# A change to a kernel

A Trainium2 kernel in raw Bass for eight cores. Each change is traced through the code before it is run; then its result is given, and at the end why.

## The inputs

From the reference program:

~~~python
kernel_name = 'mk_decoder_preln_d1_seqx_r4_9e0da5'
~~~

The reference program's inputs, by name, type and shape, before any split over the cores:

~~~text
x: float32 [32, 128, 256]
ctx_1024: float32 [32, 128, 256]
L0_attn_time_decay: float32 [256]
L0_attn_time_first: float32 [256]
L0_attn_time_mix_k: float32 [1, 1, 256]
L0_attn_time_mix_v: float32 [1, 1, 256]
L0_attn_time_mix_r: float32 [1, 1, 256]
L0_attn_W_key: float32 [256, 256]
L0_attn_W_value: float32 [256, 256]
L0_attn_W_receptance: float32 [256, 256]
L0_attn_W_output: float32 [256, 256]
L0_xattn_Wi: float32 [256, 256]
L0_xattn_bi: float32 [256]
L0_xattn_Wg: float32 [256, 256]
L0_xattn_bg: float32 [256]
L0_xattn_A: float32 [256, 256]
L0_xattn_Bm: float32 [256, 256]
L0_xattn_Wo: float32 [256, 256]
L0_xattn_bo: float32 [256]
L0_xattn_decay: float32 [1, 16, 1]
L0_ffn_w_gate: float32 [1024, 256]
L0_ffn_w_up: float32 [1024, 256]
L0_ffn_w_down: float32 [256, 1024]
~~~

## The kernel

This version passes the check below. Parts that the changes do not touch are left out, as marked.

~~~python
from collections import namedtuple
from contextlib import ExitStack
import concourse.bass as bass
from concourse import mybir
F32 = mybir.dt.float32
F16 = mybir.dt.float16
BF16 = mybir.dt.bfloat16
ALU = mybir.AluOpType
ACT = mybir.ActivationFunctionType
AX = mybir.AxisListType
CORES = 8
BATCH, T, D = 32, 128, 256
# ... lines 13 to 15 left out
H = D // P
# ... lines 17 to 26 left out
RATIO_MAX = 2.0 ** 64
PRE_SCALE = 64.0
STEPS = [32, 32, 32, 32]
NCH = len(STEPS)
SMAX = max(STEPS)
TOKMAX = SMAX * B
Chunk = namedtuple("Chunk", "c p steps n first end seg set")
def make_chunks():
    out, t, seen = [], 0, {}
    for c, s in enumerate(STEPS):
        k = seen.get(s, 0)
        seen[s] = k + 1
        out.append(Chunk(c, c % 2, s, s * B, t, t + s, s + 1, (s, k % 2)))
        t += s
    return out
CHUNKS = make_chunks()
# ... lines 43 to 60 stand in the diff
def ring_done(g):
    return 1 + RING_READY + sum(at <= g for at in RING_STEPS)
COLS = ["decay_rate", "first", "mix_k", "mix_v", "mix_r", "bi", "bg", "retain"]
def wait(eng, sem, value):
    if value > 0:
        eng.wait_ge(sem, value)
def run(step, start, pre, post, late, once, end):
    for piece, *part in start:
        piece(*part)
    for g in range(T):
        if step is not None:
            step(CHUNKS[[s.end > g for s in CHUNKS].index(True)], g)
        for at, piece, *part in once:
            if at == g:
                piece(*part)
        for s in CHUNKS[:-1]:
            for at, piece, *part in (late if s.c == NCH - 2 else post):
                if s.end + at == g:
                    piece(s, *part)
        for s in CHUNKS[1:]:
# ... lines 81 to 87 left out
def weight_pieces(piece, at, which=pieces(0, 1, 2)):
    assert len(at) == len(which)
    return [(g, piece, *mj) for g, mj in zip(at, which)]
SUM_START = pieces(0)
SUM_SCALAR = pieces(1, part=slice(0, 4)) + pieces(2, part=slice(0, 7))
SUM_VECTOR = pieces(1, part=slice(4, 8)) + pieces(2, part=slice(7, 8))
def decoder_layer(nc, x_d, ctx_d, cols_d, wk_d, wv_d, wr_d, wo_d, wi_d, wg_d, a_d, bm_d, wx_d,
                  bo_d, gate_d, up_d, down_d, out_d):
    with ExitStack() as ctx:
# ... lines 97 to 113 left out
        wk, wv, wr, wo, wi, wg, wx = (sb(n, [P, H, D]) for n in ("wk", "wv", "wr", "wo", "wi", "wg", "wx"))
# ... lines 115 to 126 left out
        warm = sb("warm", [P, WARM_N], F16)
        nhalf, eps = sb("nhalf", [P, 1]), sb("eps", [P, 1])
        magic, magic16, nmagic16 = (sb(n, [P, 1]) for n in ("magic", "magic16", "nmagic16"))
        wdec, nfirst, bgh = sb("wdec", [P, H]), sb("nfirst", [P, H]), sb("bgh", [P, H])
# ... lines 131 to 134 left out
        dec_seg = {n: sb(f"dec_seg{n}", [P, H, B, n + 1]) for n in sorted(set(STEPS))}
        kseg, vseg, oseg, aseg, bseg, bvseg, pseg, qseg = (
            {s: seg_tile(n, s) for s in SETS}
            for n in ("kseg", "vseg", "oseg", "aseg", "bseg", "bvseg", "pseg", "qseg"))
        taur1 = step_tile("taur1", FIRST.set)
        dif = [{s: step_tile(f"dif{i}", s) for s in SETS} for i in range(3)]
# ... lines 141 to 143 left out
        ret_dec = {n: sb(f"ret_dec{n}", [P, H, B, n + 1]) for n in sorted(set(STEPS))}
# ... lines 145 to 151 left out
        xk_now, xkT = (sb(n, [P, H, FIRST.n]) for n in ("xk_now", "xkT"))
# ... lines 153 to 168 left out
        ld_w = {n: sem(f"ld_{n}") for n in ("wk", "wv", "wr", "wo", "wi", "wg", "a", "bm", "wx")}
        ld_ffn = sems("ld_gate", "ld_up", "ld_down")
        zeroed, s_const, s_ident16, s_exp_w, s_cols, s_wdec, s_seg = sems(
            "zeroed", "s_const", "s_ident16", "s_exp_w", "s_cols", "s_wdec", "s_seg")
# ... lines 173 to 184 left out
        s_dif = sems("s_dif_decay", "s_dif_key", "s_dif_bonus")
        s_kvr = sems("s_k", "s_v", "s_r")
        s_o, s_exp, s_q, s_p, s_bv, carried_o = sems("s_o", "s_exp", "s_q", "s_p", "s_bv", "carried_o")
        carried_q, carried_p, carried_r = sems("carried_q", "carried_p", "carried_r")
        s_fq, s_den, s_rec, s_fp, s_num, s_numg, s_y = sems("s_fq", "s_den", "s_rec", "s_fp", "s_num", "s_numg", "s_y")
        pe_att, s_x2, s_x2bo, pe_xn2T = sems("pe_att", "s_x2", "s_x2bo", "pe_xn2T")
        s_csq, s_retr, s_ret, pe_inp, s_inp, pe_gate, s_tau, s_ginp = sems(
            "s_csq", "s_retr", "s_ret", "pe_inp", "s_inp", "pe_gate", "s_tau", "s_ginp")
        s_hi, s_lo, pe_rec, s_state = sems("s_hi", "s_lo", "pe_rec", "s_state")
        s_ring = sem("s_ring")
        s_taur1, s_silu = sems("s_taur1", "s_silu")
        pe_wx, s_x3, s_am3, s_amc, s_ramc, s_qs, s_xqm, pe_xqT, s_xqT = sems(
            "pe_wx", "s_x3", "s_am3", "s_amc", "s_ramc", "s_qs", "s_xqm", "pe_xqT", "s_xqT")
        pe_gu, s_th, s_eg, s_h, s_amh, s_amax, s_hmax, s_rmax, s_qh = sems(
            "pe_gu", "s_th", "s_eg", "s_h", "s_amh", "s_amax", "s_hmax", "s_rmax", "s_qh")
# ... lines 200 to 206 stand in the diff
            return t[:].rearrange("p h b t -> p (h b t)")
        def by_tb(t):
            return t.rearrange("p h b t -> p h t b")
        def tokens(t, s):
            return t[:, :, 0:s.n].rearrange("p h (t b) -> p h t b", b=B)
        def halves(ps, s):
            return ps[:, 0:H * s.n].rearrange("p (h n) -> p h n", h=H)
        def kvr_bank(s, i):
            return (ps_x, ps_f, ps_gu[0])[i] if s.c == 0 else ps_a
        def triples(first, n):
            a = first % RING * B * H * 3
            return ps_ring[:, a:a + n * B * H * 3].rearrange("p (b h i) -> p b h i", h=H, i=3)
        def spare_bank(g):
            return ps_rec[1 - CHUNKS[[s.end > g for s in CHUNKS].index(True)].p]
        def hidden_bank(s, u):
            return (*ps_gu, ps_a, ps_x)[u] if s is LAST else ps_gu[u % 2]
        def as_hbt(ps, s):
            return ps[:, 0:H * s.n].rearrange("p (h t b) -> p h b t", h=H, t=s.steps)
        def recs(chunks):
            return (len(REC_PARTS) - 1) * (chunks - 1) + 1 if chunks else 0
        def difference(eng, s, m):
            wait(eng, s_o, s.c + 1)
            before, now = hb(oseg[s.set][:, :, :, 0:s.steps]), hb(oseg[s.set][:, :, :, 1:s.seg])
            k = hb(kseg[s.set][:, :, :, 1:s.seg])
            a, b = ((before, now), (k, now), (before, k))[m]
            eng.tensor_tensor(hb(dif[m][s.set][:]), a, b, ALU.subtract).then_inc(s_dif[m], 1)
        def numerator(eng, s):
            wait(eng, s_fp, s.c + 1)
            eng.tensor_tensor(hb(num[s.set][:]), hb(fp[s.set][:]), hb(vseg[s.set][:, :, :, 1:s.seg]),
                               ALU.add).then_inc(s_num, 1)
        def weighted(eng, s):
            eng.tensor_tensor(hb(bvseg[s.set][:, :, :, 1:s.seg]), hb(bseg[s.set][:, :, :, 1:s.seg]),
                              hb(vseg[s.set][:, :, :, 1:s.seg]), ALU.mult).then_inc(s_bv, 1)
        def quotient(eng, s):
            wait(eng, s_numg, s.c + 1)
            wait(eng, s_rec, recs(s.c + 1))
            eng.tensor_tensor(tokens(yT[s.p], s), by_tb(numg[s.set][:]), by_tb(rec[s.set][:]),
                               ALU.mult).then_inc(s_y, 1)
        def normalise(eng, s, k, src, dst):
            n = s.n
            wait(eng, s_rs[k], s.c + 1)
            eng.tensor_scalar(dst, src, mv[k][s.p][0:n, 0:1], rs[k][s.p][0:n, 0:1], ALU.subtract, ALU.mult)\
                .then_inc(s_xn[k], 1)
        def norm1(eng, s):
            normalise(eng, s, 0, xin[0:s.n, s.c, :], xn1[s.p][0:s.n])
        def norm2(eng, s):
            normalise(eng, s, 1, x2[s.p][0:s.n], xn2[s.p][0:s.n])
        def gated_inp(eng, s):
            wait(eng, s_tau, s.c + 1)
            w = slice(0, s.n)
            eng.tensor_tensor(ginp[s.p][:, :, w], tau[s.p][:, :, w], inp[s.p][:, :, w], ALU.mult).then_inc(s_ginp, 1)
        def centre3(eng, s):
            wait(eng, s_mv[2], s.c + 1)
            eng.tensor_scalar(xc3[s.p][0:s.n], x3[s.p][0:s.n], mv[2][s.p][0:s.n, 0:1], None, ALU.subtract)\
                .then_inc(s_xn[2], 1)
        block = ctx.enter_context(nc.Block())
        @block.sync
        def _(sp):
            def load_x(s):
                sp.dma_start(xin[0:s.n, s.c, :], x_d[s.first * B:s.end * B]).then_inc(ld_x[s.c], 16)
            def weight(name, t, src):
# ... lines 268 to 275 stand in the diff
            weight("a", a32, a_d)
            weight("bm", ab, bm_d)
            sp.dma_start(bo[:], bo_d).then_inc(ld_bo, 16)
            weight("wi", wi, wi_d)
            weight("wg", wg, wg_d)
            for m, src in enumerate((gate_d, up_d, down_d)):
                sp.dma_start(w_in[:, m, :], src).then_inc(ld_ffn[m], 16)
            weight("wx", wx, wx_d)
            for s in CHUNKS[2:]:
                load_x(s)
            for s in CHUNKS:
                sp.wait_ge(s_out, s.c + 1)
                sp.dma_start(out_d[s.first * B:s.end * B], ot[s.p][0:s.n, :]).then_inc(stored[s.c], 16)
            for s in CHUNKS:
                sp.wait_ge(stored[s.c], 16)
        @block.gpsimd
        def _(pool):
# ... lines 293 to 299 left out
            first = CHUNKS[0].set
# ... lines 301 to 306 left out
            for k in SETS:
                pool.memset(aseg[k][:, :, :, 0:1], 0.0)
            pool.wait_ge(zeroed, 1)
            pool.affine_select(out=ident[:], in_=ident[:], compare_op=ALU.not_equal, fill=1.0, base=0,
                               pattern=[[-1, P]], channel_multiplier=1).then_inc(s_const, 1)
            pool.wait_ge(s_const, 1)
            pool.tensor_scalar(ident16[:], ident[:], 1.0, 0.0, ALU.mult, ALU.add).then_inc(s_ident16, 1)
            def on_pool(piece):
                return lambda s, *part: piece(pool, s, *part)
            def denominator(s):
                wait(pool, s_fq, s.c + 1)
                pool.tensor_scalar(hb(den[s.set][:]), hb(fq[s.set][:]), 2.0, 2.0, ALU.mult, ALU.add).then_inc(s_den, 1)
            def rstd(s, k):
                n = s.n
                wait(pool, s_mv[k], s.c + 1)
                pool.tensor_tensor(ve[k][s.p][0:n], mv[k][s.p][0:n, 1:2], eps[0:n], ALU.add).then_inc(s_ve[k], 1)
                wait(pool, s_ve[k], s.c + 1)
                pool.tensor_tensor(rs[k][s.p][0:n], ve[k][s.p][0:n], nhalf[0:n], ALU.pow).then_inc(s_rs[k], 1)
            def gate_scales(s):
# ... lines 326 to 329 left out
                pool.tensor_scalar(sgh[p][0:n], amc[p][0:n], w_127[0:n, 0:1], 2.0 if s is LAST else 1.0, ALU.mult,
                                   ALU.mult).then_inc(s_sgh, 1)
                wait(pool, s_sgh, s.c + 1)
                pool.tensor_scalar(hsc[p][0:n], amc[p][0:n], w_127[0:n, 1:2],
                                   1.0 if s is LAST else sgh[p][0:n, 0:1], ALU.mult, ALU.mult).then_inc(s_hsc, 1)
            def down_scale(s):
# ... lines 336 to 340 left out
            def mix_weights_r(now):
                if now:
                    pool.wait_ge(ld_small, 16)
                    pool.wait_ge(ld_w["wr"], 16)
# ... lines 345 to 347 left out
                for h in range(H):
                    share = cols[:, 4, h:h + 1] if now else unmix[:, 2, h:h + 1]
                    last = pool.tensor_scalar(dst[:, h], wr[:, h], share, 0.0, ALU.mult, ALU.add)
                last.then_inc(done, 1)
            def carry(s, t_from, t_to, ready, done):
# ... lines 353 to 355 left out
                pool.tensor_copy(hb(t_to[CHUNKS[s.c + 1].set][:, :, :, 0:1]),
                                 hb(t_from[s.set][:, :, :, s.steps:s.seg])).then_inc(done, 1)
            def weigh(s):
                wait(pool, s_exp, 3 * s.c + 2)
                wait(pool, s_kvr[1], s.c + 1)
                weighted(pool, s)
            def gate_y(s):
                wait(pool, s_taur1, s.c + 1)
                wait(pool, s_num, s.c + 1)
                pool.tensor_tensor(hb(numg[s.set][:]), hb(taur1[:]), hb(num[s.set][:]), ALU.mult).then_inc(s_numg, 1)
            def residual_bias(s):
# ... lines 367 to 369 left out
                pool.tensor_tensor(x2bo[0:s.n, s.c], x2[s.p][0:s.n], bo[0:s.n], ALU.add).then_inc(s_x2bo, 1)
            def ternary(m, j):
                pool.wait_ge(s_wclip, WPIECES * m + j + 1)
                w = slice(j * WP, (j + 1) * WP)
                pool.tensor_scalar(w_q[:, m, w], w_in[:, m, w], -MAGIC, 1.0, ALU.add, ALU.mult).then_inc(s_wq, 1)
            run(None, start=[
                (rstd, FIRST, 0), (mix_weights_r, True), (mix_weights_r, False), (rstd, SECOND, 0),
                (numerator, pool, FIRST), (gate_y, FIRST),
                (carry, FIRST, oseg, kseg, s_o, carried_o), (carry, FIRST, qseg, bseg, s_q, carried_q),
                (carry, FIRST, pseg, bvseg, s_p, carried_p), (rstd, FIRST, 1),
                (carry, FIRST, rseg, cseg, s_retr, carried_r),
            ], pre=[
                (-49, rstd, 0), (-30, on_pool(difference), 0), (-29, on_pool(difference), 1),
                (-28, on_pool(difference), 2), (-25, weigh), (-25, denominator), (-21, on_pool(numerator)),
                (-18, on_pool(quotient)), (-13, rstd, 1), (-5, carry, pseg, bvseg, s_p, carried_p), (-4, residual_bias),
                (-3, carry, qseg, bseg, s_q, carried_q), (-3, carry, oseg, kseg, s_o, carried_o),
# ... lines 386 to 398 stand in the diff
            def step(s, g):
                k = g - s.first
                wait(act, pe_rec, g + 1)
                if g == 0 or g in RING_STEPS:
                    act.wait_ge(s_ring, ring_done(g))
                if g == T - 1:
                    state = states[s.p][:, :, k * B:(k + 1) * B]
                else:
                    state = triples(g + 1, 1)[:, :, :, 2].rearrange("p b h -> p h b")
                act.activation(state, halves(ps_rec[s.p], s)[:, :, k * B:(k + 1) * B], ACT.Tanh,
                               scale=1.0 / PRE_SCALE).then_inc(s_state, 1)
            def mix_weights_now(i):
                act.wait_ge(ld_w[("wk", "wv")[i]], 16)
                for h in range(H):
                    last = act.activation(w_now[i][:, h], (wk, wv)[i][:, h], ACT.Copy, scale=cols[:, 2 + i, h:h + 1])
                last.then_inc(s_w_now[i], 1)
            def denominator(s):
                wait(act, s_fq, s.c + 1)
                act.activation(den[s.set][:], fq[s.set][:], ACT.Copy, scale=2.0, bias=2.0).then_inc(s_den, 1)
            def square_ctx(s):
                if s.c == 0:
                    act.wait_ge(ld_ctx, 16)
                act.activation(hb(cseg[s.set][:, :, :, 1:s.seg]), hb(cin[:, :, :, s.first:s.end]), ACT.Square)\
                    .then_inc(s_csq, 1)
            def evac_norm(s):
                wait(act, pe_xnT, s.c + 1)
                if s is FIRST:
                    act.activation(xnT[:, 0, B:B + s.end * B], halves(ps_a, s)[:, 0], ACT.Copy).then_inc(s_xnT_half, 1)
                    act.activation(xnT[:, 1, B:B + s.end * B], halves(ps_a, s)[:, 1], ACT.Copy).then_inc(s_xnT, 1)
                    return
                act.activation(xnT[:, :, B + s.first * B:B + s.end * B], halves(ps_a, s), ACT.Copy)\
                    .then_inc(s_xnT, 1)
            def evac_k(s):
                wait(act, pe_kvr[0], s.c + 1)
                act.activation(kseg[s.set][:, :, :, 1:s.seg], as_hbt(kvr_bank(s, 0), s), ACT.Copy).then_inc(s_kvr[0], 1)
            def evac_v(s):
                wait(act, pe_kvr[1], s.c + 1)
                act.activation(vseg[s.set][:, :, :, 1:s.seg], as_hbt(kvr_bank(s, 1), s), ACT.Copy).then_inc(s_kvr[1], 1)
            def evac_r(s):
                wait(act, pe_kvr[2], s.c + 1)
                act.activation(taur[s.set][:], as_hbt(kvr_bank(s, 2), s), ACT.Tanh, scale=0.5).then_inc(s_kvr[2], 1)
            def one_more(s):
# ... lines 441 to 449 stand in the diff
                last.then_inc(s_exp, 1)
            def exp_key(s):
                wait(act, s_dif[1], s.c + 1)
                act.activation(hb(bseg[s.set][:, :, :, 1:s.seg]), hb(dif[1][s.set][:]), ACT.Exp).then_inc(s_exp, 1)
            def exp_bonus(s):
                wait(act, s_dif[2], s.c + 1)
                for h in range(H):
                    last = act.activation(ratio[s.set][:, h], dif[2][s.set][:, h], ACT.Exp, bias=nfirst[:, h:h + 1])
                last.then_inc(s_exp, 1)
            def evac_inp(s):
                wait(act, pe_inp, s.c + 1)
                for h in range(H):
                    last = act.activation(inp[s.p][:, h, 0:s.n], halves(ps_x, s)[:, h], ACT.Identity,
                                          bias=cols[:, 5, h:h + 1])
                last.then_inc(s_inp, 1)
# ... lines 465 to 470 left out
            def weight_sum(m, j):
                act.wait_ge(ld_ffn[m], 16)
                k = (SUM_START + SUM_SCALAR).index((m, j))
# ... lines 474 to 489 left out
            def silu_tanh(s, u):
# ... lines 491 to 500 left out
                act.activation(eg_last[:, u], hidden_bank(s, u)[0:s.n, 0:UW], ACT.Silu, scale=sgh[s.p][0:s.n, 0:1])\
                    .then_inc(s_silu, 1)
            def take_silu_table():
                act.activation(idle[:], nhalf[:], ACT.Silu)
            def quantise_h(s, q):
                wait(act, s_qh, s.c + 1)
                wait(act, pe_hqT, HALVES * (s.c - 1) + q + 1)
                w = slice(q * INNER // HALVES, (q + 1) * INNER // HALVES)
                act.activation(hqm[0:s.n, w], hid[0:s.n, w], ACT.Identity, scale=qh[0:s.n, 0:1],
                               bias=magic16[0:s.n, 0:1]).then_inc(s_hq[q], 1)
            def evac_hq(s, q):
                k = NK // HALVES
                wait(act, pe_hqT, HALVES * s.c + q + 1)
                wait(act, pe_dn, s.c)
                act.activation(hqT[:, k * q:k * (q + 1), 0:s.n],
                               ps_gu[q][:, 0:k * s.n].rearrange("p (k n) -> p k n", k=k),
# ... lines 517 to 528 stand in the diff
                (26, silu_tanh, 3),
# ... lines 530 to 536 stand in the diff
        @block.vector
        def _(dve):
            dve.memset(warm[:], 0.0).then_inc(s_warm, 1)
            for n in dec_seg:
                dve.memset(dec_seg[n][:], 0.0)
            dve.memset(ones[:], 1.0).then_inc(s_seg, 1)
            for n in ret_dec:
                dve.memset(ret_dec[n][:], 0.0).then_inc(s_retdec, 1)
            dve.memset(triples(0, RING), 0.0).then_inc(s_ring, 1)
            dve.wait_ge(s_ident16, 1)
            for q in range(2):
                dve.memset(gs_hi[q][:, :, :, 0:1], -1.0)
            def step(s, g):
                if g == 0:
                    return
                q, k = g % 2, g - s.first
                wait(dve, s_state, g)
                dve.scalar_tensor_tensor(out=gs_hi[q][:, :, :, 2],
                                         in0=tau[s.p][:, :, k * B:(k + 1) * B].rearrange("p h b -> p b h"), scalar=1.0,
                                         in1=triples(g, 1)[:, :, :, 2], op0=ALU.add, op1=ALU.mult).then_inc(s_hi, 1)
                wait(dve, s_hi, g)
                dve.tensor_tensor_scan(gs_lo[q].rearrange("p b h i -> p (b h i)"),
                                       triples(g, 1).rearrange("p b h i -> p (b h i)"),
                                       gs_hi[q].rearrange("p b h i -> p (b h i)"), 0.0, ALU.mult, ALU.subtract)\
                    .then_inc(s_lo, 1)
            def fill(j):
                g = GROUP * j
                s = CHUNKS[[s.end > g for s in CHUNKS].index(True)]
# ... lines 565 to 568 left out
                dve.tensor_scalar(triples(g, GROUP)[:, :, :, 1].rearrange("p b h -> p h b"),
                                  tau[s.p][:, :, k:k + GROUP * B], 1.0, None, ALU.add).then_inc(s_ring, 1)
            def keep(first, last):
                s = CHUNKS[[s.end >= first for s in CHUNKS].index(True)]
# ... lines 573 to 576 left out
            def keep_group(j):
                g = GROUP * j
                keep(g + (g in [0] + [s.end for s in CHUNKS]), g + GROUP - 1)
            def constants():
                dve.wait_ge(ld_small, 16)
                dve.wait_ge(s_seg, 1)
# ... lines 583 to 585 left out
                dve.tensor_scalar(wdec[:], wdec[:], -1.0, None, ALU.mult).then_inc(s_wdec, 1)
                dve.wait_ge(s_wdec, 1)
                for n in dec_seg:
                    for h in range(H):
                        dve.tensor_scalar(dec_seg[n][:, h, :, 1:], dec_seg[n][:, h, :, 1:], wdec[:, h:h + 1], None,
                                          ALU.add)
                    last = dve.memset(dec_seg[n][:, :, :, 0:1], NEG)
                last.then_inc(s_seg, 1)
            def retention_decay():
                dve.wait_ge(s_retdec, len(ret_dec))
                for n in ret_dec:
                    for h in range(H):
                        last = dve.tensor_scalar(ret_dec[n][:, h, :, 1:], ret_dec[n][:, h, :, 1:], cols[:, 7, h:h + 1],
                                                 None, ALU.add)
                last.then_inc(s_seg, 1)
            def retention(s):
                wait(dve, s_csq, s.c + 1)
                wait(dve, carried_r, s.c)
                if s.c == 0:
                    dve.wait_ge(s_seg, 3)
                dve.tensor_tensor_scan(flat(rseg[s.set]), flat(ret_dec[s.steps]), flat(cseg[s.set]), 0.0,
                                       ALU.mult, ALU.add).then_inc(s_retr, 1)
            def recurrence_weights(part):
                if part == 0:
                    dve.wait_ge(ld_w["a"], 16)
                    dve.wait_ge(ld_w["bm"], 16)
                    dve.scalar_tensor_tensor(out=ab[:], in0=a32[:], scalar=0.5, in1=ab[:], op0=ALU.mult, op1=ALU.add)\
# ... lines 613 to 620 left out
                else:
                    dve.wait_ge(s_ahi, 1)
                    dve.scalar_tensor_tensor(out=a_lo[:], in0=an[:], scalar=-1.0, in1=a_hi[:], op0=ALU.mult,
                                             op1=ALU.subtract).then_inc(s_alo, 1)
            def weight_sum(m, j):
                dve.wait_ge(ld_ffn[m], 16)
                dve.tensor_reduce(w_sum[:, m, j:j + 1], w_in[:, m, j * WP:(j + 1) * WP], AX.X, ALU.add,
                                  apply_absolute_value=True).then_inc(s_wsum_vector, 1)
            def weight_totals(m0, m1):
                dve.wait_ge(s_wsum, len([m for m, _ in SUM_START + SUM_SCALAR if m < m1]))
                dve.wait_ge(s_wsum_vector, len([m for m, _ in SUM_VECTOR if m < m1]))
                dve.tensor_reduce(w_tot[:, m0:m1], w_sum[:, m0:m1, :], AX.X, ALU.add).then_inc(s_wpart, 1)
            def weight_scales(m0, m1):
# ... lines 634 to 641 left out
                dve.reciprocal(w_rec[:, m0:m1], w_mean[:, m0:m1]).then_inc(s_wscale, 1)
# ... lines 643 to 651 left out
            def on_dve(piece):
                return lambda s: piece(dve, s)
            def stats1(s):
                wait(dve, ld_x[s.c], 16)
                stats(s, 0, xin[0:s.n, s.c, :])
            def unmixed():
                dve.wait_ge(ld_small, 16)
                dve.tensor_scalar(unmix[:], cols[:, 2:5, :], -1.0, 1.0, ALU.mult, ALU.add).then_inc(s_unmix, 1)
            def mix_keys(s):
                dve.wait_ge(s_unmix, 1)
                for h in range(H):
                    dve.wait_ge((s_xnT_half, s_xnT)[h], 1)
                    dve.tensor_scalar(xk_now[:, h], xnT[:, h, B:B + s.n], cols[:, 2, h:h + 1], None, ALU.mult)\
                        .then_inc(s_xk_now, 1)
                    dve.wait_ge(s_xk_now, h + 1)
                    dve.scalar_tensor_tensor(out=xkT[:, h], in0=xnT[:, h, 0:s.n], scalar=unmix[:, 0, h:h + 1],
                                             in1=xk_now[:, h], op0=ALU.mult, op1=ALU.add).then_inc(s_xkT, 1)
            def weigh(s):
                wait(dve, s_exp, 3 * s.c + 2)
                wait(dve, s_kvr[1], s.c + 1)
                weighted(dve, s)
            def mix_weights_before(i):
                dve.wait_ge(s_unmix, 1)
                dve.wait_ge(ld_w[("wk", "wv")[i]], 16)
                for h in range(H):
                    last = dve.tensor_scalar(w_before[i][:, h], (wk, wv)[i][:, h], unmix[:, i, h:h + 1], None, ALU.mult)
# ... lines 678 to 688 stand in the diff
                dve.tensor_tensor_scan(flat(qseg[s.set]), flat(aseg[s.set]), flat(bseg[s.set]), 0.0,
                                       ALU.mult, ALU.add).then_inc(s_q, 1)
            def scan_p(s):
                wait(dve, s_bv, s.c + 1)
                wait(dve, carried_p, s.c)
                dve.tensor_tensor_scan(flat(pseg[s.set]), flat(aseg[s.set]), flat(bvseg[s.set]), 0.0,
                                       ALU.mult, ALU.add).then_inc(s_p, 1)
            def bonus_q(s):
                wait(dve, s_exp, 3 * s.c + 3)
                wait(dve, s_q, s.c + 1)
                dve.scalar_tensor_tensor(out=hb(fq[s.set][:]), in0=hb(ratio[s.set][:]), scalar=RATIO_MAX,
                                         in1=hb(qseg[s.set][:, :, :, 0:s.steps]), op0=ALU.min, op1=ALU.mult)\
                    .then_inc(s_fq, 1)
            def bonus_p(s):
                wait(dve, s_p, s.c + 1)
                dve.scalar_tensor_tensor(out=hb(fp[s.set][:]), in0=hb(ratio[s.set][:]), scalar=RATIO_MAX,
                                         in1=hb(pseg[s.set][:, :, :, 0:s.steps]), op0=ALU.min, op1=ALU.mult)\
                    .then_inc(s_fp, 1)
            def reciprocal(s, j):
                wait(dve, s_den, s.c + 1)
                a, b = REC_PARTS[j:j + 2] if s.c else (REC_PARTS[0], REC_PARTS[-1])
                w = slice(*(H * B * s.steps * i // REC_PARTS[-1] for i in (a, b)))
                dve.reciprocal(flat(rec[s.set])[:, w], flat(den[s.set])[:, w])\
                    .then_inc(s_rec, 1)
            def gate_y(s):
                wait(dve, s_kvr[2], s.c + 1)
                wait(dve, s_num, s.c + 1)
                dve.scalar_tensor_tensor(out=hb(numg[s.set][:]), in0=hb(taur[s.set][:]), scalar=1.0,
                                         in1=hb(num[s.set][:]), op0=ALU.add, op1=ALU.mult).then_inc(s_numg, 1)
            def residual1(s):
                wait(dve, pe_att, s.c + 1)
                wait(dve, s_x2bo, s.c - 1)
                dve.tensor_tensor(x2[s.p][0:s.n], xin[0:s.n, s.c, :], ps_x[0:s.n, 0:D], ALU.add).then_inc(s_x2, 1)
            def stats2(s):
                wait(dve, s_x2, s.c + 1)
                stats(s, 1, x2[s.p][0:s.n])
            def retained(s):
                wait(dve, pe_xn2T, s.c + 1)
                wait(dve, s_retr, s.c + 1)
                dve.tensor_tensor(tokens(ret[s.p], s),
                                  ps_x[:, 0:H * s.n].rearrange("p (h t b) -> p h t b", h=H, b=B),
                                  by_tb(rseg[s.set][:, :, :, 1:s.seg]), ALU.mult).then_inc(s_ret, 1)
            def residual2(s):
                wait(dve, pe_wx, s.c + 1)
                wait(dve, s_x2bo, s.c + 1)
                dve.tensor_tensor(x3[s.p][0:s.n], ps_f[0:s.n, 0:D], x2bo[0:s.n, s.c], ALU.add).then_inc(s_x3, 1)
# ... lines 735 to 741 left out
            def scales3(s):
# ... lines 743 to 748 left out
                dve.reciprocal(ramc[p][0:n], amc[p][0:n]).then_inc(s_ramc, 1)
# ... lines 750 to 752 left out
            def quantise_x(s):
                wait(dve, s_qs, s.c + 1)
                dve.tensor_scalar(xqm[s.p][0:s.n], xc3[s.p][0:s.n], qs[s.p][0:s.n, 0:1], MAGIC16, ALU.mult, ALU.add)\
                    .then_inc(s_xqm, 1)
            def gate_silu(s, u):
                wait(dve, s_th, UNITS * s.c + u + 1)
                wait(dve, s_h, UNITS * s.c + u - 1)
                dve.scalar_tensor_tensor(out=eg[u % 2][0:s.n], in0=th[u % 2][0:s.n], scalar=1.0,
                                         in1=hidden_bank(s, u)[0:s.n, 0:UW], op0=ALU.add, op1=ALU.mult)\
                    .then_inc(s_eg, 1)
            def hidden(s, u):
# ... lines 764 to 772 left out
            def hidden_max(s, u):
# ... lines 774 to 779 left out
            def hidden_scales(s):
# ... lines 781 to 786 left out
                dve.reciprocal(rmax[0:n], hmax[s.p][0:n]).then_inc(s_rmax, 1)
# ... lines 788 to 792 left out
            def residual3(s):
# ... lines 794 to 797 left out
                dve.scalar_tensor_tensor(out=ot[s.p][0:s.n], in0=ps_x[0:s.n, 0:D], scalar=dq[s.p][0:s.n, 0:1],
                                         in1=x3[s.p][0:s.n], op0=ALU.mult, op1=ALU.add).then_inc(s_out, 1)
            def quantise_h1(s):
                q = HALVES - 1
                wait(dve, s_qh, s.c + 1)
                wait(dve, pe_hqT, HALVES * s.c)
                w = slice(q * INNER // HALVES, (q + 1) * INNER // HALVES)
                dve.tensor_scalar(hqm[0:s.n, w], hid[0:s.n, w], qh[0:s.n, 0:1], MAGIC16, ALU.mult, ALU.add)\
                    .then_inc(s_hq[q], 1)
            def evac_hq1(s):
                q, k = HALVES - 1, NK // HALVES
                wait(dve, pe_hqT, HALVES * (s.c + 1))
                wait(dve, pe_dn, s.c)
                dve.tensor_scalar(hqT[:, k * q:k * (q + 1), 0:s.n],
                                  ps_gu[q][:, 0:k * s.n].rearrange("p (k n) -> p k n", k=k), -MAGIC16, None, ALU.add)\
# ... lines 813 to 844 stand in the diff
                + [(s.end, keep, s.end, s.end) for s in CHUNKS[:-1]]
                + weight_pieces(weight_sum, SUM_AT_VECTOR, SUM_VECTOR) + weight_pieces(clip_weights, CLIP_AT), end=[
                (residual2, LAST), (stats3, LAST), (centre3, dve, LAST), (absmax3, LAST), (scales3, LAST),
                (quantise_x, LAST), (hidden_last, LAST, 0), (hidden_last, LAST, 1), (hidden_max, LAST, 0),
                (hidden_last, LAST, 2), (hidden_max, LAST, 1), (hidden_last, LAST, 3), (hidden_max, LAST, 2),
                (hidden_max, LAST, 3),
                (hidden_scales, LAST), (quantise_h1, LAST), (evac_hq1, LAST), (residual3, LAST)])
        @block.tensor
        def _(pe):
            pe.wait_ge(s_warm, 1)
            def keep_warm(n, spare=ps_rec[1], add=False):
                for a in range(0, n, WARM_N):
                    w = min(WARM_N, n - a)
                    pe.matmul(spare[:, 0:w], warm[:, 0:P], warm[:, 0:w], start=not add, stop=True,
                              skip_group_check=add)
# ... lines 860 to 892 left out
            def norm1_T(s):
                wait(pe, s_xn[0], s.c + 1)
                wait(pe, *((s_xnT, 1) if s is SECOND else (s_kvr[2], s.c)))
                transposes(ps_a, xn1[s.p], s).then_inc(pe_xnT, 1)
            def mixed_keys(s, k):
                if k == 0:
                    pe.wait_ge(ld_w["wk"], 16)
                wait(pe, s_xkT, k + 1)
                for m in range(H):
                    last = pe.matmul(halves(kvr_bank(s, 0), s)[:, m], wk[:, k, m * P:(m + 1) * P], xkT[:, k],
# ... lines 903 to 918 left out
            def att_out(s, k):
                if k == 0:
                    if s.c == 0:
                        pe.wait_ge(ld_w["wo"], 16)
# ... lines 923 to 929 left out
            def norm2_T(s):
                wait(pe, s_xn[1], s.c + 1)
                transposes(ps_x, xn2[s.p], s).then_inc(pe_xn2T, 1)
            def inp_mm(s, m):
                if m == 0:
                    if s.c == 0:
                        pe.wait_ge(ld_w["wi"], 16)
# ... lines 937 to 940 left out
            def gate_mm(s, m):
                if m == 0:
                    if s.c == 0:
                        pe.wait_ge(ld_w["wg"], 16)
# ... lines 945 to 948 left out
            def preactivation(s, gated, m):
                if m == 0:
# ... lines 951 to 954 left out
                    else:
                        wait(pe, s_state, CHUNKS[s.c - 1].first)
# ... lines 957 to 960 left out
                if s is FIRST and gated and m == H - 1:
                    last.then_inc(pe_rec, 1)
            def state_out(s, k):
                if k == 0:
                    if s.c == 0:
                        pe.wait_ge(ld_w["wx"], 16)
                    if s is LAST:
# ... lines 968 to 982 left out
            def gate_up(s, u):
# ... lines 984 to 990 left out
                elif s is not LAST:
# ... lines 992 to 998 left out
            def hidden_T(s, q):
# ... lines 1000 to 1005 left out
            def down(s, q):
                if q == 0:
# ... lines 1008 to 1010 left out
                    if s is LAST:
# ... lines 1012 to 1015 left out
                                     start=(k == 0), stop=(k == NK - 1))
                if q == HALVES - 1:
                    last.then_inc(pe_dn, 1)
            pre = [
                (-47, norm1_T),
                (-45, kvr, 0, 0, False), (-44, kvr, 0, 0, True), (-43, kvr, 0, 1, False), (-42, kvr, 0, 1, True),
                (-29, kvr, 1, 0, False), (-28, kvr, 1, 0, True), (-27, kvr, 1, 1, False), (-26, kvr, 1, 1, True),
                (-24, kvr, 2, 0, False), (-23, kvr, 2, 0, True), (-22, kvr, 2, 1, False), (-21, kvr, 2, 1, True),
                (-17, att_out, 0), (-16, att_out, 1), (-11, norm2_T), (-9, inp_mm, 0), (-8, inp_mm, 1),
                (-6, gate_mm, 0), (-5, gate_mm, 1), (-4, preactivation, 0, 0), (-3, preactivation, 0, 1),
                (-2, preactivation, 1, 0), (-1, preactivation, 1, 1),
            ]
            post = [
                (0, state_out, 0), (1, state_out, 1), (10, xq_T), (13, gate_up, 0), (14, gate_up, 1),
                (18, gate_up, 2), (25, gate_up, 3), (34, hidden_T, 0), (34, hidden_T, 1), (39, down, 0),
                (44, down, 1),
# ... lines 1032 to 1039 stand in the diff
            columns = {norm1_T: 4 * H * P, kvr: 4 * H * P, att_out: 4 * D, norm2_T: 4 * H * P, inp_mm: 4 * H * P,
                       gate_mm: 4 * H * P, preactivation: 4 * H * P, state_out: 4 * D, xq_T: H * P,
                       gate_up: 2 * H * UW, weight_total: 4 * P, hidden_T: INNER // HALVES,
                       down: INNER // HALVES // P * D}
            placed = [(s.first + at, columns[piece]) for s in CHUNKS[1:] for at, piece, *_ in pre]
            placed += [(s.end + at, columns[piece]) for s in CHUNKS[:-1]
                       for at, piece, *_ in (late if s.c == NCH - 2 else post)]
            weight_sums = [(14, weight_total, 0, 2), (17, weight_total, 2, 3)]
            placed += [(at, columns[piece]) for at, piece, *_ in weight_sums]
            once = list(weight_sums)
            for g in range(T):
                missing = BUSY - sum(n for at, n in placed if at == g)
                if missing > 0:
                    once.append((g, keep_warm, missing, spare_bank(g),
# ... lines 1054 to 1062 stand in the diff
            ], pre=pre, post=post, late=late, once=once, end=[
                (state_out, LAST, 0), (state_out, LAST, 1), (keep_warm, 12 * WARM_N, ps_rec[0]), (xq_T, LAST),
                (keep_warm, 2 * WARM_N, ps_rec[0]), (gate_up, LAST, 0), (gate_up, LAST, 1), (gate_up, LAST, 2), (gate_up, LAST, 3),
                (keep_warm, 19 * WARM_N, ps_rec[0]), (hidden_T, LAST, 0), (hidden_T, LAST, 1), (keep_warm, 2 * WARM_N, ps_rec[0]),
                (down, LAST, 0), (down, LAST, 1)])
def kernel(**inputs):
    import numpy as np
    import concourse.bacc as bacc
    from concourse.bass_utils import run_bass_kernel_spmd
    get = {k: np.asarray(v) for k, v in inputs.items()}
    a_, x_, f_ = "L0_attn_", "L0_xattn_", "L0_ffn_"
    def half_cols(a):
        return a.reshape(H, P).T
    def by_rows(a):
        return a.T.reshape(-1, P, a.shape[0]).transpose(1, 0, 2)
    cols = [get[a_ + "time_decay"], get[a_ + "time_first"], get[a_ + "time_mix_k"], get[a_ + "time_mix_v"],
            get[a_ + "time_mix_r"], get[x_ + "bi"], get[x_ + "bg"],
            np.repeat(get[x_ + "decay"].reshape(-1), D // get[x_ + "decay"].size)]
    shared = {
        "cols": np.stack([half_cols(c.reshape(-1)) for c in cols], axis=1),
        "wk": by_rows(get[a_ + "W_key"]), "wv": by_rows(get[a_ + "W_value"]),
# ... lines 1084 to 1088 left out
        "down": by_rows(get[f_ + "w_down"]).reshape(P, -1),
# ... lines 1090 to 1099 left out
    names = ["x", "ctx", "cols", "wk", "wv", "wr", "wo", "wi", "wg", "a", "bm", "wx", "bo", "gate", "up", "down"]
# ... lines 1101 to 1106 left out
~~~

## The check

Each version is built for the chip and then run in the instruction-level simulator with its race detector on. The run must end, and the outputs must be finite and agree with the reference within bounds. A version can fail by a data race, a semaphore race, a deadlock, NaN or inf, wrong values, a read of memory that it has not written, or a refusal by the build. The simulator fills memory that was never written with NaN and refuses most reads of bytes that still belong to an earlier tile.

## Change 1, to the kernel above

~~~diff
--- before.py
+++ after.py
@@ -43,18 +43,20 @@
 FIRST, SECOND, LAST = CHUNKS[0], CHUNKS[1], CHUNKS[-1]
 SETS = sorted({s.set for s in CHUNKS})
 SUM_AT = [1, 2, 4, 6, 7, 8, 9, 10, 11, 12, 13]
-SUM_AT_VECTOR = [2, 3, 4, 5, 8]
+SUM_AT_VECTOR = [0, 2, 3, 6, 7]
 ROUND_AT = [17, 18, 19, 20, 21, 22, 23, 24, 26, 27, 29, 30, 31, 32, 33, 34, 36, 38, 39, 40, 42, 45, 52, 54]
-CLIP_AT = [21, 21, 23, 23, 24, 24, 25, 26, 28, 29, 31, 31, 32, 36, 36, 36, 38, 47, 47, 47, 56, 56, 57, 57]
-TERNARY_AT = [22, 23, 24, 25, 26, 27, 28, 29, 30, 31, 32, 33, 40, 41, 42, 43, 45, 50, 51, 52, 57, 58, 59, 60]
+CLIP_AT = [19, 19, 21, 21, 23, 23, 24, 25, 27, 28, 30, 31, 32, 34, 38, 39, 47, 47, 55, 56, 57, 57, 58, 58]
+TERNARY_AT = [20, 21, 22, 23, 24, 25, 26, 27, 29, 30, 32, 33, 37, 38, 41, 42, 50, 51, 56, 57, 58, 59, 60, 61]
 WARM_N = 512
 BUSY = 1400
 RING, GROUP = 16, 8
 GROUPS = T // GROUP
+FILL_AHEAD = [1, 2, 1, 2]
+KEEP_AFTER = [7, 7, 9, 7]
 def fill_step(j):
-    return GROUP * j - 2
+    return GROUP * j - FILL_AHEAD[j % 4]
 def keep_step(j):
-    return GROUP * j + GROUP - 1
+    return GROUP * j + KEEP_AFTER[j % 4]
 RING_READY = 1
 RING_STEPS = sorted([fill_step(j) for j in range(RING_READY, GROUPS)] + [keep_step(j) for j in range(GROUPS)]
                     + [s.end for s in CHUNKS[:-1]])
@@ -200,7 +202,7 @@
         pe_hqT, pe_dn, s_out = sems("pe_hqT", "pe_dn", "s_out")
         HALVES = 2
         s_hq, s_hqT = ([sem(f"{n}{q}") for q in range(HALVES)] for n in ("s_hq", "s_hqT"))
-        REC_PARTS = [0, 1, 2, 5, 8]
+        REC_PARTS = [0, 1, 4, 7, 8]
         def hb(t):
             return t.rearrange("p h b t -> p (h b) t")
         def flat(t):
@@ -268,8 +270,9 @@
                 sp.dma_start(t[:], src).then_inc(ld_w[name], 16)
             load_x(CHUNKS[0])
             sp.dma_start(cols[:], cols_d).then_inc(ld_small, 16)
+            weight("wk", wk, wk_d)
+            load_x(CHUNKS[1])
             weight("wv", wv, wv_d)
-            load_x(CHUNKS[1])
             weight("wr", wr, wr_d)
             sp.dma_start(cin[:], ctx_d).then_inc(ld_ctx, 16)
             weight("wo", wo, wo_d)
@@ -386,13 +389,12 @@
                 (-3, carry, rseg, cseg, s_retr, carried_r),
                 (-3, on_pool(gated_inp)),
             ], post=[(5, on_pool(centre3)), (6, rstd, 2), (9, gate_scales), (32, down_scale)],
-                late=[(5, on_pool(centre3)), (6, rstd, 2), (9, gate_scales), (26, down_scale)],
+                late=[(5, on_pool(centre3)), (6, rstd, 2), (9, gate_scales), (28, down_scale)],
                 once=[(4, residual_bias, FIRST)]
                 + weight_pieces(ternary, TERNARY_AT),
                 end=[(rstd, LAST, 2), (gate_scales, LAST), (down_scale, LAST)])
         @block.scalar
         def _(act):
-            act.dma_start(wk[:], wk_d).then_inc(ld_w["wk"], 16)
             act.wait_ge(ld_small, 16)
             act.activation(wdec[:], cols[:, 0, :], ACT.Exp).then_inc(s_exp_w, 1)
             act.wait_ge(s_ident16, 1)
@@ -441,9 +443,10 @@
                 wait(act, s_kvr[2], s.c + 1)
                 act.activation(taur1[:], taur[s.set][:], ACT.Copy, bias=1.0).then_inc(s_taur1, 1)
             def exp_decay(s):
-                if s.c == 0:
-                    act.wait_ge(s_wdec, 1)
                 wait(act, s_dif[0], s.c + 1)
+                if s is FIRST:
+                    act.activation(hb(aseg[s.set][:, :, :, 1:s.seg]), hb(dif[0][s.set][:]), ACT.Exp).then_inc(s_exp, 1)
+                    return
                 for h in range(H):
                     last = act.activation(aseg[s.set][:, h, :, 1:s.seg], dif[0][s.set][:, h], ACT.Exp,
                                           bias=wdec[:, h:h + 1])
@@ -517,12 +520,13 @@
                                ACT.Identity, bias=nmagic16[:, 0:1]).then_inc(s_hqT[q], 1)
             run(step, start=[
                 (evac_norm, FIRST), (mix_weights_now, 1), (mix_weights_now, 0), (evac_k, FIRST),
-                (exp_decay, FIRST), (exp_key, FIRST), (exp_bonus, FIRST), (evac_v, FIRST), (denominator, FIRST),
-                (evac_norm, SECOND), (evac_r, FIRST), (one_more, FIRST), (square_ctx, FIRST),
-            ] + [(weight_sum, *mj) for mj in SUM_START] + [
+                (exp_key, FIRST), (exp_decay, FIRST), (exp_bonus, FIRST), (evac_v, FIRST), (denominator, FIRST),
+                (evac_r, FIRST), (one_more, FIRST), (square_ctx, FIRST),
+            ] + [(weight_sum, *mj) for mj in SUM_START[:2]] + [(evac_norm, SECOND)]
+                + [(weight_sum, *mj) for mj in SUM_START[2:]] + [
                 (evac_k, SECOND), (evac_inp, FIRST), (evac_gate, FIRST),
             ], pre=[
-                (-47, evac_norm), (-33, evac_k), (-20, square_ctx), (-29, exp_decay), (-28, exp_key), (-27, exp_bonus), (-26, evac_v),
+                (-47, evac_norm), (-33, evac_k), (-30, square_ctx), (-29, exp_decay), (-28, exp_key), (-27, exp_bonus), (-26, evac_v),
                 (-21, evac_r), (-7, evac_inp), (-4, evac_gate),
             ], post=[
                 (9, quantise_x), (11, evac_xq), (14, silu_tanh, 0), (15, silu_tanh, 1), (19, silu_tanh, 2),
@@ -530,7 +534,7 @@
                 (32, quantise_h, 0), (33, quantise_h, 1), (34, evac_hq, 0), (39, evac_hq, 1),
             ], late=[
                 (9, quantise_x), (11, evac_xq), (14, silu_tanh, 0), (15, silu_tanh, 1), (19, silu_tanh, 2),
-                (20, silu_tanh, 3), (26, quantise_h, 0), (27, quantise_h, 1), (28, evac_hq, 0), (29, evac_hq, 1),
+                (20, silu_tanh, 3), (28, quantise_h, 0), (28, quantise_h, 1), (29, evac_hq, 0), (30, evac_hq, 1),
             ], once=weight_pieces(weight_sum, SUM_AT, SUM_SCALAR) + weight_pieces(round_weights, ROUND_AT), end=[
                 (take_silu_table,), (evac_xq, LAST), (silu, LAST, 0), (silu, LAST, 1), (silu, LAST, 2), (silu, LAST, 3),
                 (quantise_h, LAST, 0), (evac_hq, LAST, 0)])
@@ -678,11 +682,18 @@
                 last.then_inc(s_w_before[i], 1)
             def scan_max(s):
                 if s.c == 0:
-                    dve.wait_ge(s_seg, 3)
+                    dve.wait_ge(s_seg, 2)
                 wait(dve, s_kvr[0], s.c + 1)
                 wait(dve, carried_o, s.c)
                 dve.tensor_tensor_scan(flat(oseg[s.set]), flat(dec_seg[s.steps]), flat(kseg[s.set]), 0.0,
                                        ALU.add, ALU.max).then_inc(s_o, 1)
+            def decay_difference(s):
+                wait(dve, s_o, s.c + 1)
+                for h in range(H):
+                    last = dve.scalar_tensor_tensor(out=dif[0][s.set][:, h], in0=oseg[s.set][:, h, :, 0:s.steps],
+                                                    scalar=wdec[:, h:h + 1], in1=oseg[s.set][:, h, :, 1:s.seg],
+                                                    op0=ALU.add, op1=ALU.subtract)
+                last.then_inc(s_dif[0], 1)
             def scan_q(s):
                 wait(dve, s_exp, 3 * s.c + 2)
                 wait(dve, carried_q, s.c)
@@ -813,32 +824,30 @@
                     .then_inc(s_hqT[q], 1)
             run(step, start=[
                 (stats1, FIRST), (unmixed,), (norm1, dve, FIRST), (constants,),
-                (mix_keys, FIRST), (mix_weights_before, 1), (mix_weights_before, 0),
-                (retention_decay,), (stats1, SECOND), (scan_max, FIRST),
-                (difference, dve, FIRST, 0), (difference, dve, FIRST, 1), (difference, dve, FIRST, 2),
-                (norm1, dve, SECOND), (scan_q, FIRST), (bonus_q, FIRST), (weigh, FIRST), (scan_p, FIRST),
-                (bonus_p, FIRST),
-                (reciprocal, FIRST, 0), (quotient, dve, FIRST), (retention, FIRST), (residual1, FIRST),
-                (stats2, FIRST), (norm2, dve, FIRST), (retained, FIRST), (recurrence_weights, 0),
-                (recurrence_weights, 1), (recurrence_weights, 2), (recurrence_weights, 3), (gated_inp, dve, FIRST),
-                (fill, 0),
+                (mix_keys, FIRST), (stats1, SECOND), (mix_weights_before, 1), (mix_weights_before, 0),
+                (scan_max, FIRST), (difference, dve, FIRST, 1), (decay_difference, FIRST), (difference, dve, FIRST, 2),
+                (scan_q, FIRST), (bonus_q, FIRST), (weigh, FIRST), (scan_p, FIRST), (bonus_p, FIRST),
+                (reciprocal, FIRST, 0), (quotient, dve, FIRST), (norm1, dve, SECOND), (retention_decay,),
+                (residual1, FIRST), (stats2, FIRST), (retention, FIRST), (norm2, dve, FIRST), (retained, FIRST),
+                (recurrence_weights, 0), (recurrence_weights, 1), (recurrence_weights, 2), (recurrence_weights, 3),
+                (gated_inp, dve, FIRST), (fill, 0),
             ], pre=[
-                (-50, stats1), (-48, on_dve(norm1)), (-31, scan_max), (-26, scan_q), (-25, bonus_q), (-23, scan_p),
-                (-23, reciprocal, 0), (-22, bonus_p), (-22, reciprocal, 1), (-21, reciprocal, 2),
-                (-20, reciprocal, 3), (-19, gate_y), (-17, retention),
+                (-50, stats1), (-48, on_dve(norm1)), (-31, scan_max), (-28, retention), (-27, scan_q),
+                (-26, bonus_q), (-23, scan_p), (-22, bonus_p), (-22, reciprocal, 0), (-21, reciprocal, 1),
+                (-20, reciprocal, 2), (-19, reciprocal, 3), (-19, gate_y),
                 (-15, residual1), (-14, stats2), (-12, on_dve(norm2)), (-10, retained),
             ], post=[
                 (2, residual2), (3, stats3), (7, absmax3), (8, scales3),
                 (16, gate_silu, 0), (17, hidden, 0), (19, gate_silu, 1), (19, hidden_max, 0), (20, hidden, 1),
-                (21, hidden_max, 1), (21, gate_silu, 2), (22, hidden, 2), (23, hidden_max, 2), (28, gate_silu, 3),
-                (29, hidden, 3), (30, hidden_max, 3), (31, hidden_scales), (46, residual3),
+                (21, hidden_max, 1), (21, gate_silu, 2), (23, hidden, 2), (24, hidden_max, 2), (27, gate_silu, 3),
+                (28, hidden, 3), (29, hidden_max, 3), (30, hidden_scales), (47, residual3),
             ], late=[
                 (2, residual2), (3, stats3), (7, absmax3), (8, scales3),
-                (16, gate_silu, 0), (17, hidden, 0), (17, gate_silu, 1), (18, hidden, 1), (19, hidden_max, 0),
-                (20, hidden_max, 1), (21, gate_silu, 2), (22, hidden, 2), (22, gate_silu, 3), (23, hidden, 3),
-                (23, hidden_max, 2), (24, hidden_max, 3), (25, hidden_scales), (31, residual3),
+                (16, gate_silu, 0), (17, hidden, 0), (18, gate_silu, 1), (19, hidden, 1), (20, hidden_max, 0),
+                (20, hidden_max, 1), (21, gate_silu, 2), (23, hidden, 2), (24, gate_silu, 3), (25, hidden, 3),
+                (26, hidden_max, 2), (26, hidden_max, 3), (27, hidden_scales), (31, residual3),
             ], once=[
-                (8, weight_totals, 0, 2), (15, weight_scales, 0, 2),
+                (9, weight_totals, 0, 2), (15, weight_scales, 0, 2),
                 (15, weight_totals, 2, 3), (19, weight_scales, 2, 3)]
                 + [(fill_step(j), fill, j) for j in range(RING_READY, GROUPS)]
                 + [(keep_step(j), keep_group, j) for j in range(GROUPS)]
@@ -1032,8 +1041,8 @@
             ]
             late = [
                 (0, state_out, 0), (1, state_out, 1), (10, xq_T), (13, gate_up, 0), (14, gate_up, 1),
-                (18, gate_up, 2), (19, gate_up, 3), (27, hidden_T, 0), (28, hidden_T, 1), (29, down, 0),
-                (30, down, 1),
+                (18, gate_up, 2), (19, gate_up, 3), (29, hidden_T, 0), (30, hidden_T, 1), (30, down, 0),
+                (31, down, 1),
             ]
             def all_kvr(s, i):
                 return [(kvr, s, i, m, before) for m in range(H) for before in (False, True)]
@@ -1054,9 +1063,8 @@
                                  any(s.first - 5 <= g < s.first for s in CHUNKS[1:])))
             run(step, start=[(norm1_T, FIRST)]
                 + [(mixed_keys, FIRST, 0), (mixed_keys, FIRST, 1)] + all_kvr(FIRST, 1) + all_kvr(FIRST, 2)
-                + [(norm1_T, SECOND), (keep_warm, 2 * WARM_N)] + all_kvr(SECOND, 0)
-                + [(keep_warm, 4 * WARM_N), (att_out, FIRST, 0), (att_out, FIRST, 1),
-                (keep_warm, 6 * WARM_N), (norm2_T, FIRST), (keep_warm, 2 * WARM_N), (inp_mm, FIRST, 0),
+                + [(keep_warm, 8 * WARM_N), (att_out, FIRST, 0), (att_out, FIRST, 1), (norm1_T, SECOND),
+                (keep_warm, WARM_N)] + all_kvr(SECOND, 0) + [(norm2_T, FIRST), (keep_warm, 2 * WARM_N), (inp_mm, FIRST, 0),
                 (inp_mm, FIRST, 1), (keep_warm, WARM_N), (gate_mm, FIRST, 0), (gate_mm, FIRST, 1),
                 (preactivation, FIRST, 0, 0), (preactivation, FIRST, 0, 1),
                 (preactivation, FIRST, 1, 0), (preactivation, FIRST, 1, 1),
~~~

### Trace

1. The hunks, in order.
 a. `SUM_AT_VECTOR`, `CLIP_AT`, `TERNARY_AT`: slots of weight pieces; `FILL_AHEAD`, `KEEP_AFTER` move `fill`/`keep_group` (`ps_ring`, `s_ring`).
 b. `REC_PARTS` becomes [0,1,4,7,8] (`rec`, `den`, `s_rec`).
 c. `wk` load moves from the ACT queue to SP.
 d. Pool: late `down_scale` 26 to 28.
 e. `exp_decay`: loses the `s_wdec` wait; FIRST has no bias.
 f. ACT order: `exp_key` before `exp_decay`, `evac_norm` SECOND later, `square_ctx` at -30, late quantise/evac moves.
 g. `scan_max` waits `s_seg` 2; new `decay_difference` writes `dif[0]`.
 h. DVE start, pre, post, late and once reordered.
 i. PE late slots; PE start puts `att_out` FIRST before `norm1_T` SECOND.

2. Ring timing. `fill_step`: j=1 gives 6, j=2 gives 15, j=3 gives 22, j=4 gives 31, j=15 gives 118. `keep_step`: j=0 gives 7, j=1 gives 15, j=2 gives 25, j=14 gives 121, j=15 gives 127; all lie below T. Is a fill only one step ahead visible to the scan? At g=31 ACT runs `act.wait_ge(s_ring, ring_done(g))`, whose sum counts `at <= 31` and so includes fill(4). It then increments `s_state` to 32, and DVE step 32 does `wait(dve, s_state, g)`. The RAW is covered across engines. No cycle arises: fill(4) follows DVE step 31, which needs only ACT step 30.

3. Does the late keep at 25 lose states? Group 2 occupies positions 16 to 23; its slots are reused by group 4, whose first state is written by ACT step 31. ACT step 25 already waited for the ring count that includes that keep. Duplicates such as 15 (fill 2 and keep 1) are counted twice and incremented twice. `states` for chunk 0 are finished by keep(3) at 31 and `keep(32, 32)` at 32, as before.

4. Weight pieces. The lists have 5, 24 and 24 entries. Vector sums of m=1 fall at 0, 2, 3, 6 and scalar ones at 1, 2, 4, 6, before totals at 9; PE `weight_total` is at 14 and scales at 15. Each clip follows its round: 17→19, 24→25, 34→39, 54→58. Each ternary follows its clip: 19→20, 39→42, 58→61. m=0 and m=1 are done by 42, before `gate_up` at 45, and m=2 by 61, before `down` at 71. Nothing points backward in time.

5. `REC_PARTS` has four parts still, so `recs(c+1)` is still 4c+1. The bounds are 256·i/8 = 0, 32, 128, 224, 256: complete cover. Pre slots -22 to -19 follow Pool's `denominator` at -25 and precede `quotient` at -18.

6. `wk` on SP: `weight("wk", wk, wk_d)` increments `ld_w["wk"]` by 16 under its own semaphore. The readers `mix_weights_now`, `mix_weights_before` and `mixed_keys` wait for it. SP issues all loads before its first wait.

7. `decay_difference`. Per head it computes (`oseg[0:steps]` + `wdec`) − `oseg[1:seg]`, so the later biasless Exp equals the old exp(before − now + `wdec`). Operands are SBUF, all starting at partition 0, with a `[P,1]` pointer scalar: legal on VectorE. Is `wdec` landed? The Trainium skill's VectorE page says the DRAIN does not make a same-engine read safe, but `constants` runs `dve.wait_ge(s_wdec, 1)` earlier on this queue. `oseg` is covered by `wait(dve, s_o, s.c + 1)`.

8. Removed ACT wait on `s_wdec`. For chunks 1 to 3 ACT reads `wdec` as bias. It has already met `s_dif[0] >= 1`, which DVE raised after its own wait on `s_wdec`; the order is transitive. Could Pool's chunk 1 increment satisfy ACT's first wait instead? Pool needs `s_o >= 2`, which comes from `scan_max` of chunk 1, after `scan_q` FIRST, which waits on ACT's two exponentials. It cannot.

9. `s_exp` order. FIRST now does key, decay, bonus. `scan_q` and `weigh` wait for 2, meaning both; `bonus_q` waits for 3. The swap is harmless. For later chunks ACT is at -29, -28, -27, `scan_q` at -27, `bonus_q` at -26: consistent.

10. `s_seg`. `ones` gives 1, `constants` gives 2, `retention_decay` gives 3. `scan_max` FIRST now precedes `retention_decay`, and a wait of 3 would hang; the new value 2 fits and covers `dec_seg`. `retention` FIRST still waits for 3, after `retention_decay`.

11. Start deadlock check. PE `att_out` FIRST needs the DVE quotient, which needs Pool `gate_y`, which needs ACT `one_more`. ACT reaches that before `evac_norm` SECOND, so it is not blocked on `norm1_T` SECOND. Pool's `rstd` SECOND needs `stats1` SECOND, which DVE runs before `scan_max`. `norm1` SECOND precedes `residual1`. PE `kvr` SECOND needs ACT's evacuation, preceded by two sums needing only a load. `retention` FIRST needs `s_csq`, also issued before that evacuation. No cycle.

12. Banks in the start. `norm1_T` SECOND writes `ps_a` after `s_xnT >= 1`; `att_out` writes `ps_x` after the chain through `evac_k`; `norm2_T` FIRST writes `ps_x` after `s_xn[1]`, behind `residual1`. These are separate banks, or ordered.

13. Earlier `square_ctx` and `retention`. Chunk 2 squares at g=34 into `cseg` set 0, last read by `retention` FIRST in DVE's start; ACT step 0 waits `s_ring` 2, which includes `fill(0)` behind it. Chunk 2's `retention` at 36 waits `carried_r` 2, produced by Pool at 29. Chunk 3's at 68 waits `carried_r` 3, so the carry reading `rseg` set 1 is past, and `retained` of chunk 1 ran on DVE at 22.

14. Gated layer. Late: PE `gate_up` 3 at 19 needs the bank freed by `hidden` 1, now also at 19. DVE's `hidden` 1 needs nothing PE issues after step 19, so PE merely stalls. `hidden_scales` 27, quantise 28, `hidden_T` 29/30, evacuations 29/30, `down` 30/31, `residual3` 31: each consumer follows its producer.

15. `residual3` in post moves from 46 to 47. For chunk 0 that is DVE g=79, reading `ps_x`, while PE `att_out` of chunk 3 is also at 96−17 = 79. Before, PE's recurrence step 79 could have ordered them implicitly. Is there now an explicit wait? The deciding lines of `att_out` are left out; nothing printed shows the wait missing.

16. Forecast. No printed line yields a cycle, a lost increment or an unwritten read. The riskiest new access is `decay_difference` reading `wdec`, closed by `dve.wait_ge(s_wdec, 1)`. The residual doubt is the `ps_x` reuse at g=79, whose wait cannot be seen. The version is expected to pass.

Verdict before the run: it passes the check (chance of passing: 82 in 100).

### Result

The version passed the check. It also gave the right result on a Trainium2 chip.

## Why change 1 passed

A near version deadlocked:

~~~text
DeadlockException: Deadlock detected!
simulate(): machine quiescent with 26 timeline(s) still parked — deadlock:
  core 0 I-122: parked on SemWait { wait: SyncWait { sync_type: semaphore, id: 196, ant_name: Some("s_fp"), wait_mode: sem_ge_imm, wait_value: Some(1), wait_reg: None }, receive_overhead_ns: 35 }
  core 0 I-2086: parked on SemWait { wait: SyncWait { sync_type: semaphore, id: 199, ant_name: Some("s_y"), wait_mode: sem_ge_imm, wait_value: Some(1), wait_reg: None }, receive_overhead_ns: 29 }
[cut]
~~~

From that version to this one:

~~~diff
--- before.py
+++ after.py
@@ -683,5 +683,5 @@
             def scan_max(s):
                 if s.c == 0:
-                    dve.wait_ge(s_seg, 3)
+                    dve.wait_ge(s_seg, 2)
                 wait(dve, s_kvr[0], s.c + 1)
                 wait(dve, carried_o, s.c)
~~~

The riskiest point is DVE's start order. `s_seg` is raised three times there: by the `ones` memset, by the last memset of `constants`, and by `retention_decay`. The change moves `(retention_decay,)` behind `(norm1, dve, SECOND)`, so `(scan_max, FIRST)` now stands ahead of the third increment on the same queue. VectorE's queue is strict FIFO (skill page), so only two counts can exist when `scan_max` waits. `dve.wait_ge(s_seg, 2)` is met. It still covers `dec_seg`, which `constants` finishes with its increment. Apart from the in-place update in `retention_decay`, the printed code reads `ret_dec` only in `retention`, which keeps `dve.wait_ge(s_seg, 3)` and comes after `retention_decay`.

The near version differs only in that value: with 3, DVE stops at `scan_max` and never reaches the instruction that would supply the third count. `scan_p` and `bonus_p` never run, so `s_fp` stays 0. I-122, parked on `s_fp` at 1, is likely Pool's `numerator` FIRST. I-2086, on `s_y` at 1, is likely PE's `att_out` FIRST. The DVE entry itself is not among the printed lines. The rule comes from the code's counts and queue order.

The new decay path also holds. `exp_decay` loses its `s_wdec` wait, but its `s_dif[0]` wait follows DVE's own `dve.wait_ge(s_wdec, 1)`.

The trace in hindsight. The forecast was right. Step 10 decided it: it counted 1, 2, 3 on `s_seg` and noted that a wait of 3 "would hang", which is the near version's deadlock. Steps 7 and 8 close the new `wdec` path.

The fill, keep, round, clip, ternary and `REC_PARTS` numbers recount as written.

Step 14's bank claim for `gate_up` rests on left-out waits. Step 15 leaves open the `ps_x` reuse by `residual3` and `att_out`, both at g=79, because the lines of `att_out` are left out. The clean race-detector run settles that for the simulator. The chip run gave the right result but does not by itself prove the ordering.

To carry over. When pieces are reordered on one engine's queue, recount every semaphore that the queue both raises and waits on: of the queue's own increments, a wait may ask only for those that stand ahead of it, and it must still cover the data read next.
